# A change to a kernel

A Trainium2 kernel in raw Bass. Each change is traced through the code before it is run; then its result is given, and at the end why.

## The inputs

From the reference program:

~~~python
kernel_name = 'mk_recurrent_d1_jaxref_r4_f577cb'
_drawn_inputs = setup_inputs
def setup_inputs(seed: int=0):
    np.random.seed(seed)
    _w = jnp.asarray
    def _L0_attn_setup():
        import jax, jax.numpy as jnp
        import numpy as np
        NUM_HEADS = 16
        key = jax.random.key(seed)
        ks = jax.random.split(key, 5)
        B, S, H = (2, 512, 256)
        scale = 0.02
        return {'x': jax.random.normal(ks[0], (B, S, H), dtype=jnp.float32), 'w_qkv': jax.random.normal(ks[1], (H, 3 * H), dtype=jnp.float32) * scale, 'b_qkv': jax.random.normal(ks[2], (3 * H,), dtype=jnp.float32) * scale, 'w_out': jax.random.normal(ks[3], (H, H), dtype=jnp.float32) * scale, 'b_out': jax.random.normal(ks[4], (H,), dtype=jnp.float32) * scale}
    _L0_attn_in = _L0_attn_setup()
    def _L0_ffn_setup():
        import jax, jax.numpy as jnp
        import numpy as np
        import math
        D_IN = 256
        FEATURES = (1024, 1024, 256)
        BATCH, SEQ = (8, 512)
        def _conn_dense(kernel_bool, x):
            w = jnp.where(kernel_bool, jnp.float32(1.0), jnp.float32(-1.0))
            return x @ w
        key = jax.random.key(seed)
        kx, kk0, kk1, kk2 = jax.random.split(key, 4)
        x = jax.random.normal(kx, (BATCH, SEQ, D_IN), dtype=jnp.float32)
        k0 = jax.random.randint(kk0, (2 * D_IN, FEATURES[0]), 0, 2).astype(jnp.bool_)
        k1 = jax.random.randint(kk1, (FEATURES[0], FEATURES[1]), 0, 2).astype(jnp.bool_)
        k2 = jax.random.randint(kk2, (FEATURES[1], FEATURES[2]), 0, 2).astype(jnp.bool_)
        s0 = jnp.asarray(1.0 / math.sqrt(2 * D_IN), dtype=jnp.float32)
        s1 = jnp.asarray(1.0 / math.sqrt(FEATURES[0]), dtype=jnp.float32)
        s2 = jnp.asarray(1.0 / math.sqrt(FEATURES[1]), dtype=jnp.float32)
        return {'x': x, 'k0': k0, 'k1': k1, 'k2': k2, 's0': s0, 's1': s1, 's2': s2}
    _L0_ffn_in = _L0_ffn_setup()
    _d = {'L0_attn_x': _L0_attn_in['x'], 'L0_attn_w_qkv': _L0_attn_in['w_qkv'], 'L0_attn_b_qkv': _L0_attn_in['b_qkv'], 'L0_attn_w_out': _L0_attn_in['w_out'], 'L0_attn_b_out': _L0_attn_in['b_out'], 'L0_ffn_k0': _L0_ffn_in['k0'], 'L0_ffn_k1': _L0_ffn_in['k1'], 'L0_ffn_k2': _L0_ffn_in['k2'], 'L0_ffn_s0': _L0_ffn_in['s0'], 'L0_ffn_s1': _L0_ffn_in['s1'], 'L0_ffn_s2': _L0_ffn_in['s2']}
    _x0 = _d['L0_attn_x']
    _d['L0_attn_x'] = jax.random.normal(jax.random.fold_in(jax.random.key(seed), 1), (4, 2048, 256), dtype=_x0.dtype)
    del _x0
    return _d
def setup_inputs(seed=0):
    import zlib
    import numpy as np
    out = dict(_drawn_inputs(seed))
    spreads = {}
    factors = {'L0_attn_w_qkv': 6.412,
     'L0_attn_b_qkv': 6.394,
     'L0_attn_w_out': 4.859,
     'L0_attn_b_out': 5.461}
    for name, (base, spread) in spreads.items():
        noise = np.random.default_rng([zlib.crc32(name.encode()), seed]).standard_normal(out[name].shape)
        drawn = base * np.exp(spread * noise) if base else spread * noise
        out[name] = jnp.asarray(drawn.astype(out[name].dtype))
    for name, factor in factors.items():
        out[name] = (out[name] * factor).astype(out[name].dtype)
    return out
~~~

## The kernel

This version passes the check below. Parts that the changes do not touch are left out, as marked.

~~~python
from contextlib import ExitStack
import numpy as np
import concourse.bass as bass
from concourse import mybir
F32 = mybir.dt.float32
F32R = mybir.dt.float32r
U8 = mybir.dt.uint8
ALU = mybir.AluOpType
ACT = mybir.ActivationFunctionType
AX_X = mybir.AxisListType.X
P = 128
B, S, H = 4, 2048, 256
HEADS, HD = 16, 16
EPS = 1e-5
F0 = 1024
CHUNK = 512
TT = CHUNK // P
NCHUNK = B * S // CHUNK
CPB = S // CHUNK
KH = H // P
KF = F0 // P
GH = 4
NG = HEADS // GH
GROUPS = B * NG
GW = GH * HD
VW = 32
DMA = 16
HI, LO = 0, 1
SPLIT = 2
Q_PARTS = (HI, HI, LO)
K_PARTS = (HI, LO, HI)
PARTS = len(Q_PARTS)
DEPTH = HD * PARTS
DEPTH_MAX = DEPTH + SPLIT
HALF = P // 2
HALVES = 2
PAIRS = GH // HALVES
PIECE = 256
PIECES = B * S // PIECE
PPC = CHUNK // PIECE
# ... lines 41 to 46 stand in the diff
    def __init__(self, nc):
        self.qk = nc.dram_tensor("qk_parts", [2, B, CPB, H, SPLIT, CHUNK], F32, kind="Internal").ap()
        self.v = nc.dram_tensor("v_plain", [NCHUNK, P, TT, H], F32, kind="Internal").ap()
        self.xT = nc.dram_tensor("xn_T", [NCHUNK, P, KH, CHUNK], F32, kind="Internal").ap()
        self.gate = nc.dram_tensor("gate", [NCHUNK, P, TT, H], F32, kind="Internal").ap()
        self.oT = nc.dram_tensor("heads_T", [NCHUNK, H, CHUNK], F32, kind="Internal").ap()
        self.sums = nc.dram_tensor("sums", [NCHUNK, HEADS, CHUNK], F32, kind="Internal").ap()
        self.inv = nc.dram_tensor("inv_sums", [NCHUNK, HEADS, CHUNK], F32, kind="Internal").ap()
class Kept:
    def __init__(self, nc, ctx):
        def sb(name, shape, dt=F32):
            return ctx.enter_context(nc.sbuf_tensor("k_" + name, shape, dt))
        self.identity = sb("identity", [P, P])
        self.mask = sb("mask", [P, CHUNK])
        self.w0 = sb("w0", [P, KH, F0], F32R)
        self.w1 = sb("w1", [P, KF, F0], F32R)
        self.w2 = sb("w2", [P, KF, H], F32R)
        self.sign = sb("sign", [P, 2])
# ... lines 65 to 72 stand in the diff
            return ctx.enter_context(nc.sbuf_tensor("a_" + name, shape, dt))
        def pb(name, shape):
            return ctx.enter_context(nc.psum_tensor("a_" + name, shape, F32))
        def sem(name):
            return ctx.enter_context(nc.semaphore("a_" + name))
# ... lines 78 to 83 left out
        negative = sb("negative", [P, 2])
# ... lines 85 to 91 stand in the diff
        var = sb("var", [P, TT])
        std = sb("std", [P, TT])
        inv = sb("inv", [P, TT])
        newton = sb("newton", [P, TT])
        rstd = sb("rstd", [P, TT])
        xT = [sb(f"xT{n}", [P, KH, CHUNK]) for n in range(2)]
        xT_hi = [sb(f"xT_hi{n}", [P, KH, CHUNK], F32R) for n in range(2)]
        xT_lo = [sb(f"xT_lo{n}", [P, KH, CHUNK], F32R) for n in range(2)]
        qk_parts = [sb(f"qk_parts{n}", [P, 2 * KH, SPLIT, CHUNK], F32R) for n in range(2)]
        v_out = [sb(f"v_out{n}", [P, TT, H]) for n in range(2)]
        qk_ps = pb("qk_ps", [P, 2 * KH, CHUNK])
        v_ps = pb("v_ps", [P, VU, 2, H])
        turned = pb("turned", [P, KH, CHUNK])
        consts = sem("consts")
        scales_loaded, biases_loaded = sem("scales_loaded"), sem("biases_loaded")
        wqkv_loaded = sem("wqkv_loaded")
# ... lines 108 to 114 stand in the diff
        waited = sem("waited")
        ln_stat, ln_aggr, ln_step = sem("ln_stat"), sem("ln_aggr"), sem("ln_step")
        var_ready, std_ready = sem("var_ready"), sem("std_ready")
# ... lines 118 to 124 stand in the diff
        qk_stored = [sem(f"qk_stored{n}") for n in range(2)]
        v_stored = [sem(f"v_stored{n}") for n in range(2)]
        xT_stored = [sem(f"xT_stored{n}") for n in range(2)]
# ... lines 128 to 143 stand in the diff
            load_x(1, 1)
            sp.dma_start(k0s[:], k0.rearrange("(a k p) f -> p (a k) f", a=2, p=P)
                         .rearrange("p (a k) f -> p a k f", a=2)).then_inc(k0_loaded, DMA)
# ... lines 147 to 155 stand in the diff
            def chunk(i, half, par, left):
                b, c = i // CPB, i % CPB
# ... lines 158 to 175 stand in the diff
                sp.wait_ge(xT_stored[par], (NCHUNK // 2 + 1) * DMA)
        @block.gpsimd
        def _(pool):
            pool.memset(kept.identity[:], 0.0).then_inc(consts, 1)
# ... lines 180 to 205 stand in the diff
            pool.wait_ge(blank, K_SLOTS + CPB + 1)
            pool.memset(kept.vst[:, :, :, :, HD:HD + 1], 1.0).then_inc(blank, 1)
            pool.affine_select(out=kept.mask[:, 0:P], in_=kept.mask[:, 0:P], pattern=[[1, P]], compare_op=ALU.is_ge,
                               fill=-3.0e38, base=0, channel_multiplier=-1).then_inc(blank, 1)
        @block.tensor
# ... lines 211 to 216 stand in the diff
                                          kept.identity[:])
                    mm.then_inc(turned_ready, 1)
            products = [(k, w, part) for k in range(KH)
                        for w, part in ((wqkv_hi, xT_hi), (wqkv_hi, xT_lo), (wqkv_lo, xT_hi))]
            def chunk(i, half, par, left):
                pe.wait_ge(xT_low, (i + 1) * KH)
                for m in range(2 * KH):
                    pe.wait_ge(qk_low, i * 2 * KH + m + 1)
                    for n, (k, w, part) in enumerate(products):
                        mm = pe.matmul(qk_ps[:, m], w[:, k, m * P:(m + 1) * P], part[par][:, k, :],
                                       start=(n == 0), stop=(n == len(products) - 1))
                    mm.then_inc(qk_ready, 1)
                if left:
                    turn(i + 1, 1 - par)
                for u in range(VU):
                    pe.wait_ge(v_done, i * VU + u + 1)
                    for t in range(2):
                        at = (2 * u + t) * P
                        for n, (k, w, part) in enumerate(products):
                            mm = pe.matmul(v_ps[:, u, t], part[par][:, k, at:at + P], w[:, k, 2 * H:3 * H],
                                           start=(n == 0), stop=(n == len(products) - 1))
                    mm.then_inc(v_ready, 1)
# ... lines 239 to 245 stand in the diff
            act.dma_start(scales[:, 1:2], s1.partition_broadcast(P)).then_inc(scales_loaded, DMA)
            act.dma_start(scales[:, 2:3], s2.partition_broadcast(P)).then_inc(scales_loaded, DMA)
            with nc.allow_non_contiguous_dma(reason="one bias per partition"):
                act.dma_start(bqk[:], b_qkv[0:2 * H].rearrange("(k p) -> p k", p=P)).then_inc(biases_loaded, DMA)
            for par in range(2):
                act.sem_inc(qk_stored[par], QK_STORES * DMA)
                act.sem_inc(v_stored[par], DMA)
                act.sem_inc(xT_stored[par], DMA)
# ... lines 254 to 265 stand in the diff
                    act.wait_ge(qk_ready, i * 2 * KH + m + 1)
                    act.activation(qk_parts[par][:, m, HI, :], qk_ps[:, m], ACT.Identity,
                                   bias=bqk[:, m:m + 1]).then_inc(qk_high, 1)
# ... lines 269 to 287 stand in the diff
            def statistics(j, half, par, tokens):
                if tokens[0] == 0:
                    dve.wait_ge(x_loaded[par], (half + 1) * DMA)
# ... lines 291 to 321 left out
            def chunk(i, half, par, left):
                def low(m):
                    dve.wait_ge(qk_high, i * 2 * KH + m + 1)
                    dve.scalar_tensor_tensor(qk_parts[par][:, m, LO, :], qk_ps[:, m], bqk[:, m:m + 1],
                                             qk_parts[par][:, m, HI, :].bitcast(F32), ALU.add, ALU.subtract
                                             ).then_inc(qk_low, 1)
                ahead = left > 1
                low(0)
                if ahead:
                    statistics(i + 2, half + 1, par, (0, 1))
                low(1)
                if ahead:
                    statistics(i + 2, half + 1, par, (2, 3))
                low(2)
                if ahead:
                    variance(i + 2)
                low(3)
                if ahead:
                    deviation(i + 2)
                if left:
# ... lines 342 to 347 stand in the diff
                if j == 1:
                    split_x(0, 0)
# ... lines 350 to 363 left out
            dve.tensor_tensor(kept.gate_scale[:, 2:3], kept.gate_scale[:, 0:1], kept.gate_scale[:, 1:2],
                              ALU.mult).then_inc(signs, 1)
            dve.wait_ge(signs, 5)
            dve.tensor_scalar(kept.gate_scale[:, 2:3], kept.gate_scale[:, 2:3], scales[:, 2:3], 4.0, ALU.mult,
# ... lines 368 to 374 stand in the diff
SIG_PARTS = 8
PV_LAG, M_LEAD = 2, 21
LEAD, CATCH_UP = 14, 40
# ... lines 378 to 391 left out
STEPS = len(main_steps())
# ... lines 393 to 399 left out
def attention_events():
    steps, units = main_steps(), max_units()
    out = []
    for n in range(GROUPS):
        base = n * STEPS
        for s, (c, kb, cols, start, stop) in enumerate(steps):
# ... lines 406 to 414 left out
        for u, (pair, ib, kc, k0) in enumerate(units):
# ... lines 416 to 421 left out
        for at, c, what in ((-32, 3, "load_q"), (-31, 3, "load_k"), (-26, 2, "load_q"), (-25, 2, "load_k"),
                            (-14, 1, "load_q"), (-4, 1, "load_k"), (0, 0, "load_q"), (1, 0, "load_k"),
# ... lines 424 to 429 stand in the diff
def pieces_in_order():
    per = PPC * CPB
    last = [PPC * c + k for c in reversed(range(NCHUNK - CPB, NCHUNK)) for k in range(PPC)]
    return list(range(PIECES - per)) + last
def network_events():
# ... lines 435 to 437 left out
    for k in range(PIECES):
        if k == 0:
            spans += [("L0", 0, q, 0, 8) for q in range(USES)]
        spans += [("L1", k, q, lo, hi) for q in range(USES) for lo, hi in ((0, 11), (11, 22), (22, 32))]
# ... lines 442 to 448 stand in the diff
        t, place = places[at * len(places) // len(spans)]
# ... lines 450 to 454 left out
        if end:
            use += 1
            if kind == "L2":
                for part in range(SIG_PARTS):
                    out.append((t + 2 + part // 2, 0.3 + 2 * (part % 2), "recip", k, part))
                out.append((t + 2 + SIG_PARTS // 2, 0.6, "gate", k))
            else:
# ... lines 462 to 488 stand in the diff
    return [(what, *args) for _, _, what, *args in sorted(events, key=lambda e: e[:2])]
def banks_of(order):
    out = {}
    last = {}
    free = {"exp": list(S_POOL), "ring": list(D_POOL), "f": list(F_POOL)}
# ... lines 494 to 500 stand in the diff
            bank = free[kind].pop(0)
# ... lines 502 to 506 left out
def attend_and_combine(nc, x, b_qkv, w_out, b_out, out, scratch, kept):
# ... lines 508 to 513 left out
    banks = banks_of(order)
# ... lines 515 to 517 left out
    NROWS = HALVES * PAIRS * TT
    with ExitStack() as ctx:
        def sb(name, shape, dt=F32):
            return ctx.enter_context(nc.sbuf_tensor("b_" + name, shape, dt))
        def pb(name, shape):
# ... lines 523 to 537 stand in the diff
        u0_hi = sb("u0_hi", [P, KF, PIECE], F32R)
        u0_lo = sb("u0_lo", [P, KF, PIECE], F32R)
# ... lines 540 to 544 left out
        wo = sb("wo", [P, KH, H])
        bo = sb("bo", [P, H])
        bv = sb("bv", [P, KH])
        gate = sb("gate", [P, TT, H])
        xs = sb("xs", [P, TT, H])
        heads_T = sb("heads_T", [P, KH, CHUNK])
# ... lines 551 to 562 stand in the diff
        exp_done = sem("exp_done")
        masked = sem("masked")
        pv_done = sem("pv_done")
        out_done = sem("out_done")
        ring_ready, ring_read = sem("ring_ready"), sem("ring_read")
        neg_done = sem("neg_done")
        max_high = sem("max_high")
        max_rows = sem("max_rows")
# ... lines 571 to 584 stand in the diff
        sig_added, sig_done = sem("sig_added"), sem("sig_done")
        gate_done, gate_stored = sem("gate_done"), sem("gate_stored")
        block = ctx.enter_context(nc.Block())
        x_t, out_t = (a.rearrange("b s h -> (b s) h") for a in (x, out))
        def chunk_of(c):
            return CPB - 1 - c
        def f_bank(use):
            return ps[:, banks["F", use][0]].rearrange("p (t n) -> p t n", t=FPU)
        @block.sync
# ... lines 594 to 621 stand in the diff
                        sp.wait_ge(v_placed, (g - 1) * CPB + chunk_of(c) + 1)
                    b, gg = g // NG, g % NG
# ... lines 624 to 635 left out
                elif what == "M":
                    uses += HALVES
                elif what == "fold_bias":
# ... lines 639 to 644 stand in the diff
                        row = gg * GW + h * HD
                        sp.dma_start(scratch.oT[b * CPB + c, row:row + HD, :], sums_T[h * VW:h * VW + HD, :]
                                     ).then_inc(o_stored[c], DMA)
                    sp.dma_start(scratch.sums[b * CPB + c, gg * GH:(gg + 1) * GH, :], sums_T[HD::VW, :]
                                 ).then_inc(o_stored[c], DMA)
                elif what == "fetch":
                    e, i = arg
                    if e > 0:
                        sp.wait_ge(y_stored, e * DMA)
                    sp.wait_ge(gate_stored, (max(pieces.index(PPC * i + k) for k in range(PPC)) + 1) * DMA)
                    sp.dma_start(gate[:], scratch.gate[i]).then_inc(fetched, DMA)
# ... lines 656 to 682 stand in the diff
                    k, = arg
# ... lines 684 to 694 left out
                elif what == "load_bias":
                    sp.dma_start(wo[:], w_out.rearrange("(k p) f -> p k f", p=P)).then_inc(weights, DMA)
                    sp.dma_start(bo[:], b_out.partition_broadcast(P)).then_inc(weights, DMA)
# ... lines 698 to 707 stand in the diff
                if what == "mask":
# ... lines 709 to 752 left out
                elif what == "bias":
# ... lines 754 to 757 left out
                    pool.tensor_tensor(gated_bias[:, rows], gate[:, rows], bo[:].unsqueeze(1).to_broadcast([P, FPU, H]),
                                       ALU.mult).then_inc(gated, 1)
                    pool.wait_ge(gated, 2 * e + half + 1)
# ... lines 761 to 772 stand in the diff
                    pe.wait_ge(exp_done, count)
                elif reader == "ring":
                    pe.wait_ge(ring_read, count)
                elif reader == "f":
                    pe.wait_ge(f_read, count)
                return ps[:, bank]
            for place, (what, *arg) in enumerate(order):
# ... lines 780 to 790 left out
                elif what == "M":
# ... lines 792 to 798 left out
                    for j in range(HALVES):
                        rows = slice(j * HALF, j * HALF + DEPTH)
                        pe.matmul(outs[j], qst[rows, c, pair, i * P:(i + 1) * P],
                                  kst[rows, k_slot(kc, g % 2), pair, k1:CHUNK], start=True, stop=True
                                  ).then_inc(ring_ready, 1)
# ... lines 804 to 809 stand in the diff
                    g, s = arg
                    c, kb, cols, start, stop = steps[s]
# ... lines 812 to 853 left out
                elif what == "project":
                    e, i, half = arg
                    dst = claimed((place, 0)).rearrange("p (t h) -> p t h", h=H)
                    pe.wait_ge(scaled, KH * (e + 1))
# ... lines 858 to 866 stand in the diff
                if what == "S":
                    g, s, pair = arg
# ... lines 869 to 902 left out
        def _(dve):
# ... lines 904 to 910 left out
            for place, (what, *arg) in enumerate(order):
# ... lines 912 to 944 left out
                elif what == "fold_bias":
                    dve.wait_ge(weights, 3 * DMA)
                    dve.tensor_tensor(bo[:], filled((place, 0))[:, 0:H], bo[:], ALU.add).then_inc(ring_read, 1)
                    dve.wait_ge(ring_read, uses)
# ... lines 949 to 964 stand in the diff
        kept = Kept(nc, ctx)
# ... lines 966 to 986 left out
~~~

## The check

Each version is built for the chip and then run in the instruction-level simulator with its race detector on. The run must end, and the outputs must be finite and agree with the reference within bounds. A version can fail by a data race, a semaphore race, a deadlock, NaN or inf, wrong values, a read of memory that it has not written, or a refusal by the build. The simulator fills memory that was never written with NaN and refuses most reads of bytes that still belong to an earlier tile.

## Change 1, to the kernel above

~~~diff
--- before.py
+++ after.py
@@ -41,6 +41,7 @@
 FPU = 2
 USES = KF // FPU
 K_SLOTS = CPB + 2
+LOADED_EARLY = (3, 2)
 def k_slot(kc, par):
     return kc if kc < 2 else 2 * kc - 2 + par
 class Scratch:
@@ -65,8 +66,22 @@
         self.gate_scale = sb("gate_scale", [P, 4])
         self.kst = sb("kst", [P, K_SLOTS, PAIRS, CHUNK], F32R)
         self.vst = sb("vst", [P, CPB, TT, GH, VW])
+        self.qst = sb("qst", [P, CPB, PAIRS, CHUNK], F32R)
+        self.xf = sb("xf", [P, KH, PIECE])
+        self.q_loaded = [ctx.enter_context(nc.semaphore(f"k_q_loaded{c}")) for c in range(CPB)]
+        self.k_loaded = [ctx.enter_context(nc.semaphore(f"k_k_loaded{c}")) for c in range(CPB)]
+        self.x_loaded = ctx.enter_context(nc.semaphore("k_x_loaded"))
+def load_parts(sp, scratch, w, dst, parts, g, c, done):
+    b, gg = g // NG, g % NG
+    for r, part in enumerate(parts):
+        src = scratch.qk[w, b, c, gg * GW:(gg + 1) * GW, part]
+        src = src.rearrange("(p j d) n -> j d p n", j=HALVES, d=HD)
+        for j in range(HALVES):
+            row = j * HALF + r * HD
+            sp.dma_start(dst[row:row + HD].bitcast(F32), src[j]).then_inc(done, DMA)
 def normalise_and_project(nc, x, w_qkv, b_qkv, k0, k1, k2, s0, s1, s2, scratch, kept):
     LN_STEPS = 3
+    FIRST_LOADS = 2
     VU = TT // 2
     with ExitStack() as ctx:
         def sb(name, shape, dt=F32):
@@ -85,7 +100,7 @@
         k0s = sb("k0s", [P, 2, KH, F0], U8)
         k1s = sb("k1s", [P, KF, F0], U8)
         k2s = sb("k2s", [P, KF, H], U8)
-        w0_parts = sb("w0_parts", [P, 2, KH, F0], F32R)
+        minus_one = sb("minus_one", [P, 1])
         xs = [sb(f"xs{n}", [P, TT, H]) for n in range(2)]
         stats = sb("stats", [P, TT, 6])
         mean_var = sb("mean_var", [P, TT, 2])
@@ -108,7 +123,7 @@
         wqkv_split = sem("wqkv_split")
         k0_loaded, k1_loaded, k2_loaded = sem("k0_loaded"), sem("k1_loaded"), sem("k2_loaded")
         signs = sem("signs")
-        w0_step = sem("w0_step")
+        w0_first = sem("w0_first")
         w_ready = sem("w_ready")
         blank = sem("blank")
         x_loaded = [sem(f"x_loaded{n}") for n in range(2)]
@@ -118,7 +133,7 @@
         rstd_ready = sem("rstd_ready")
         xn_ready = sem("xn_ready")
         turned_ready = sem("turned_ready")
-        xT_high, xT_low = sem("xT_high"), sem("xT_low")
+        xT_high, xT_low, xT_copied = sem("xT_high"), sem("xT_low"), sem("xT_copied")
         qk_ready, v_ready = sem("qk_ready"), sem("v_ready")
         qk_high, qk_low = sem("qk_high"), sem("qk_low")
         v_done = sem("v_done")
@@ -128,16 +143,13 @@
         QK_STORES = 2 * KH
         block = ctx.enter_context(nc.Block())
         x_t = x.rearrange("b s h -> (b s) h")
-        def over_chunks(engine, chunk):
-            with engine.Fori(0, NCHUNK // 2 - 2) as pair:
-                for par in range(2):
-                    chunk(2 * pair + par, pair, par, 3)
-            for i in range(NCHUNK - 4, NCHUNK):
+        def over_chunks(chunk):
+            for i in range(NCHUNK):
                 chunk(i, i // 2, i % 2, NCHUNK - 1 - i)
         @block.sync
         def _(sp):
             def load_x(j, par):
-                src = x_t[bass.ds(j * CHUNK, CHUNK), :].rearrange("(t p) h -> p t h", p=P)
+                src = x_t[j * CHUNK:(j + 1) * CHUNK, :].rearrange("(t p) h -> p t h", p=P)
                 sp.dma_start(xs[par][:], src).then_inc(x_loaded[par], DMA)
             load_x(0, 0)
             sp.dma_start(wqkv[:], w_qkv.rearrange("(k p) f -> p k f", p=P)).then_inc(wqkv_loaded, DMA)
@@ -147,9 +159,8 @@
             sp.dma_start(k1s[:], k1.rearrange("(k p) f -> p k f", p=P)).then_inc(k1_loaded, DMA)
             sp.dma_start(k2s[:], k2.rearrange("(k p) f -> p k f", p=P)).then_inc(k2_loaded, DMA)
             def store_xT(j, par):
-                sp.wait_ge(xT_high, (j + 1) * KH)
-                sp.dma_start(scratch.xT[bass.ds(j, 1)].rearrange("o p k n -> p (o k) n"),
-                             xT[par][:]).then_inc(xT_stored[par], DMA)
+                sp.wait_ge(xT_copied, (j + 1) * KH)
+                sp.dma_start(scratch.xT[j], xT[par][:]).then_inc(xT_stored[par], DMA)
             sp.wait_ge(turned_ready, KH)
             load_x(2, 0)
             store_xT(0, 0)
@@ -158,18 +169,25 @@
                 for k in range(2 * KH):
                     w, ft = k // KH, k % KH
                     sp.wait_ge(qk_low, (i + 1) * 2 * KH + k + 1)
-                    dst = scratch.qk[w, bass.ds(b, 1), bass.ds(c, 1), ft * P:(ft + 1) * P]
-                    sp.dma_start(dst.rearrange("o q p s n -> p (o q s) n"),
-                                 qk_parts[par][:, k].bitcast(F32)).then_inc(qk_stored[par], DMA)
+                    dst = scratch.qk[w, b, c, ft * P:(ft + 1) * P]
+                    sp.dma_start(dst, qk_parts[par][:, k].bitcast(F32)).then_inc(qk_stored[par], DMA)
                 if left > 2:
                     sp.wait_ge(turned_ready, (i + 2) * KH)
                     load_x(i + 3, 1 - par)
+                if left == FIRST_LOADS:
+                    sp.wait_ge(xT_stored[0], 2 * DMA)
+                    sp.dma_start(kept.xf[:], scratch.xT[0, :, :, 0:PIECE]).then_inc(kept.x_loaded, DMA)
+                    for n in range(2):
+                        sp.wait_ge(qk_stored[n], 3 * QK_STORES * DMA)
+                    sp.wait_ge(blank, K_SLOTS)
+                    for c in LOADED_EARLY:
+                        load_parts(sp, scratch, 1, kept.kst[:, k_slot(c, 0)], K_PARTS, 0, c, kept.k_loaded[c])
+                        load_parts(sp, scratch, 0, kept.qst[:, c], Q_PARTS, 0, c, kept.q_loaded[c])
+                sp.wait_ge(v_done, (i + 2) * VU)
+                sp.dma_start(scratch.v[i], v_out[par][:]).then_inc(v_stored[par], DMA)
                 if left:
                     store_xT(i + 1, 1 - par)
-                sp.wait_ge(v_done, (i + 2) * VU)
-                sp.dma_start(scratch.v[bass.ds(i, 1)].rearrange("o p t h -> p (o t) h"),
-                             v_out[par][:]).then_inc(v_stored[par], DMA)
-            over_chunks(nc.sync, chunk)
+            over_chunks(chunk)
             for par in range(2):
                 sp.wait_ge(qk_stored[par], (NCHUNK // 2 + 1) * QK_STORES * DMA)
                 sp.wait_ge(v_stored[par], (NCHUNK // 2 + 1) * DMA)
@@ -180,26 +198,10 @@
             pool.wait_ge(consts, 1)
             pool.affine_select(out=kept.identity[:], in_=kept.identity[:], pattern=[[-1, P]],
                                compare_op=ALU.not_equal, fill=1.0, base=0, channel_multiplier=1).then_inc(consts, 1)
-            pool.wait_ge(xT_low, KH)
-            pool.wait_ge(k0_loaded, DMA)
-            for k in range(KH):
-                for a in range(2):
-                    pool.tensor_scalar(w0_parts[:, a, k], k0s[:, a, k], 2.0, 0.0, ALU.mult, ALU.add).then_inc(w0_step, 1)
-            pool.wait_ge(w0_step, 2 * KH)
-            for k in range(KH):
-                for half in range(2):
-                    cols = slice(half * F0 // 2, (half + 1) * F0 // 2)
-                    pool.tensor_tensor(kept.w0[:, k, cols], w0_parts[:, 0, k, cols].bitcast(F32),
-                                       w0_parts[:, 1, k, cols].bitcast(F32), ALU.subtract).then_inc(w_ready, 1)
-            pool.wait_ge(k1_loaded, DMA)
-            for k in range(KF):
-                pool.tensor_scalar(kept.w1[:, k, :], k1s[:, k, :], 2.0, -1.0, ALU.mult, ALU.add).then_inc(w_ready, 1)
-            pool.wait_ge(k2_loaded, DMA)
-            for k in range(0, KF, 4):
-                pool.tensor_scalar(kept.w2[:, k:k + 4, :], k2s[:, k:k + 4, :], 2.0, -1.0, ALU.mult, ALU.add
-                                   ).then_inc(w_ready, 1)
+            pool.memset(minus_one[:], -1.0).then_inc(consts, 1)
             for slot in range(K_SLOTS):
                 pool.memset(kept.kst[:, slot].bitcast(F32), 1.0).then_inc(blank, 1)
+            pool.wait_ge(xT_low, KH)
             for c in range(CPB):
                 pool.memset(kept.vst[:, c], 0.0).then_inc(blank, 1)
             pool.memset(kept.mask[:], 0.0).then_inc(blank, 1)
@@ -211,6 +213,8 @@
         def _(pe):
             def turn(j, par):
                 pe.wait_ge(xn_ready, (j + 1) * TT)
+                if j > 0:
+                    pe.wait_ge(xT_copied, j * KH)
                 for ft in range(KH):
                     for t in range(TT):
                         mm = pe.transpose(turned[:, ft, t * P:(t + 1) * P], xs[par][:, t, ft * P:(ft + 1) * P],
@@ -239,7 +243,7 @@
             pe.wait_ge(consts, 2)
             turn(0, 0)
             pe.wait_ge(wqkv_split, 2)
-            over_chunks(nc.tensor, chunk)
+            over_chunks(chunk)
         @block.scalar
         def _(act):
             act.dma_start(scales[:, 0:1], s0.partition_broadcast(P)).then_inc(scales_loaded, DMA)
@@ -254,12 +258,28 @@
             def std_of(j):
                 act.wait_ge(var_ready, j + 1)
                 act.activation(std[:], var[:], ACT.Sqrt).then_inc(std_ready, 1)
-            def copy_turned(j, half, par):
+            def copy_high(j, par):
+                for ft in range(KH):
+                    act.wait_ge(turned_ready, j * KH + ft + 1)
+                    act.activation(xT_hi[par][:, ft, :], turned[:, ft, :], ACT.Copy).then_inc(xT_high, 1)
+            def copy_whole(j, half, par):
                 act.wait_ge(xT_stored[par], (half + 1) * DMA)
                 for ft in range(KH):
-                    act.wait_ge(turned_ready, j * KH + ft + 1)
-                    act.activation(xT[par][:, ft, :], turned[:, ft, :], ACT.Copy)
-                    act.activation(xT_hi[par][:, ft, :], turned[:, ft, :], ACT.Copy).then_inc(xT_high, 1)
+                    act.wait_ge(xT_low, j * KH + ft + 1)
+                    act.activation(xT[par][:, ft, :], turned[:, ft, :], ACT.Copy).then_inc(xT_copied, 1)
+            def convert(n):
+                if n < KH:
+                    act.wait_ge(k0_loaded, DMA)
+                    act.activation(kept.w0[:, n, :], k0s[:, 0, n, :], ACT.Copy, scale=2.0).then_inc(w0_first, 1)
+                elif n < KH + KF:
+                    act.wait_ge(k1_loaded, DMA)
+                    act.activation(kept.w1[:, n - KH, :], k1s[:, n - KH, :], ACT.Identity, bias=minus_one[:],
+                                   scale=2.0).then_inc(w_ready, 1)
+                elif n < KH + KF + 2:
+                    act.wait_ge(k2_loaded, DMA)
+                    four = slice((n - KH - KF) * 4, (n - KH - KF + 1) * 4)
+                    act.activation(kept.w2[:, four, :], k2s[:, four, :], ACT.Identity, bias=minus_one[:],
+                                   scale=2.0).then_inc(w_ready, 1)
             def chunk(i, half, par, left):
                 act.wait_ge(qk_stored[par], (half + 1) * QK_STORES * DMA)
                 for m in range(2 * KH):
@@ -269,19 +289,25 @@
                 if left > 1:
                     std_of(i + 2)
                 if left:
-                    copy_turned(i + 1, half + par, 1 - par)
+                    copy_high(i + 1, 1 - par)
                 act.wait_ge(v_stored[par], (half + 1) * DMA)
                 for u in range(VU):
                     act.wait_ge(v_ready, i * VU + u + 1)
                     act.activation(v_out[par][:, 2 * u:2 * u + 2, :], v_ps[:, u], ACT.Copy).then_inc(v_done, 1)
+                if left:
+                    copy_whole(i + 1, half + par, 1 - par)
+                if i > 0:
+                    convert(i - 1)
             act.sem_inc(v_done, VU)
             std_of(0)
             act.wait_ge(wqkv_loaded, DMA)
             act.activation(wqkv_hi[:], wqkv[:], ACT.Copy).then_inc(wqkv_split, 1)
-            copy_turned(0, 0, 0)
+            copy_high(0, 0)
             std_of(1)
+            copy_whole(0, 0, 0)
+            act.wait_ge(consts, 3)
             act.wait_ge(biases_loaded, DMA)
-            over_chunks(nc.scalar, chunk)
+            over_chunks(chunk)
         @block.vector
         def _(dve):
             dve.sem_inc(qk_low, 2 * KH)
@@ -342,6 +368,11 @@
                     split_x(i + 1, 1 - par)
                 if ahead:
                     scaled(i + 2, par, range(TT))
+                if KH <= i < 2 * KH:
+                    k = i - KH
+                    dve.wait_ge(w0_first, k + 1)
+                    dve.scalar_tensor_tensor(kept.w0[:, k, :], k0s[:, 1, k, :], -2.0, kept.w0[:, k, :].bitcast(F32),
+                                             ALU.mult, ALU.add).then_inc(w_ready, 1)
             for j in range(2):
                 statistics(j, 0, j, range(TT))
                 variance(j)
@@ -368,7 +399,7 @@
                               ALU.mult).then_inc(signs, 1)
             dve.wait_ge(signs, 6)
             dve.tensor_scalar(kept.gate_scale[:, 3:4], kept.gate_scale[:, 2:3], -1.0, None, ALU.mult).then_inc(signs, 1)
-            over_chunks(nc.vector, chunk)
+            over_chunks(chunk)
 KB = S // P
 P_SLOTS = 4
 U_SLOTS = 2
@@ -424,6 +455,8 @@
                             (-12, 3, "load_v"), (-8, 2, "load_v"), (-5, 1, "load_v"), (-1, 0, "load_v"),
                             (-9, 3, "place_v"), (-5, 2, "place_v"), (-1, 1, "place_v"), (3, 0, "place_v")):
             if n == 0 and what != "place_v":
+                if c in LOADED_EARLY and what != "load_v":
+                    continue
                 at = min(at, -LEAD - 1)
             out.append((base + at, 3.5, what, n, c))
     return out
@@ -442,7 +475,7 @@
         if k + 1 < PIECES:
             spans += [("L0", k + 1, q, 0, 8) for q in range(USES)]
         spans += [("L2", k, 0, lo, hi) for lo, hi in ((0, 11), (11, 22), (22, 32))]
-    out = [(-LEAD - 1, 3.6, "load_x", 0), (-LEAD - 1, 3.7, "split_x", 0)]
+    out = [(-LEAD - 1, 3.7, "split_x", 0)]
     use = split = 0
     needed = {}
     for at, (kind, k, q, lo, hi) in enumerate(spans):
@@ -462,27 +495,25 @@
                 split += 1
                 needed["L1" if kind == "L0" else "L2", k] = split
     return out
-COMBINE = (("fetch", 0), ("fetch_heads", 0), ("invert", 1), ("bias", 2), ("spread", 4), ("scale", 5),
-           ("project", 8))
-COMBINE_LATE = (("fetch", 0), ("fetch_heads", 0), ("invert", 1), ("bias", 1), ("spread", 2), ("scale", 3),
-                ("project", 5))
-COMBINE_LAST = (("fetch", -8), ("bias", -6), ("fetch_heads", 0), ("invert", 0.1), ("spread", 0.2), ("scale", 0.3),
-                ("project", 0.4))
+COMBINE = (("fetch", 0), ("fetch_heads", 0), ("bias", 2), ("invert", 3), ("spread", 5), ("scale", 6), ("project", 9))
+COMBINE_LATE = (("fetch", 0), ("fetch_heads", 0), ("bias", 1), ("invert", 2), ("spread", 3), ("scale", 4),
+                ("project", 6))
+COMBINE_LAST = COMBINE_LATE[:-1] + (("project", 5),)
 def combine_events():
     out = []
     chunks = [(n * STEPS + 4, n - NG, COMBINE) for n in range(NG, GROUPS - 1)]
     base = (GROUPS - 1) * STEPS
-    chunks += [(base, NCHUNK - CPB - 1, COMBINE), (base + 11, NCHUNK - 1, COMBINE_LATE),
-               (base + 18, NCHUNK - 2, COMBINE_LATE), (base + 28, NCHUNK - 3, COMBINE_LATE),
-               (base + STEPS + PV_LAG + 1, NCHUNK - 4, COMBINE_LAST)]
+    chunks += [(base, NCHUNK - CPB - 1, COMBINE), (base + 12, NCHUNK - 1, COMBINE_LATE),
+               (base + 20, NCHUNK - 2, COMBINE_LATE), (base + 28, NCHUNK - 3, COMBINE_LATE),
+               (base + 35, NCHUNK - 4, COMBINE_LAST)]
     for e, (t, i, stages) in enumerate(chunks):
         for n, (what, gap) in enumerate(stages):
             if what in ("bias", "scale", "project"):
-                spread = 0.5 if stages is COMBINE_LAST and what != "bias" else 1
-                out += [(t + gap + spread * half, 1.0 + 0.001 * n, what, e, i, half) for half in range(2)]
+                out += [(t + gap + half, 1.0 + 0.001 * n, what, e, i, half) for half in range(2)]
             else:
                 out.append((t + gap, 3.7 + 0.001 * n, what, e, i))
-    return out
+    out += [(base + 34, 3.9, "last_weights"), (base + STEPS + PV_LAG, 1.0, "last_sums")]
+    return out + [(base + STEPS + PV_LAG, 2.0 + half, "last_project", half) for half in range(2)]
 def in_order():
     events = attention_events() + network_events() + combine_events()
     events += [(-LEAD - 1, 3.8, "load_bias"), (4, 1.0, "fold_bias")]
@@ -494,7 +525,8 @@
     counts = {"exp": 0, "ring": 0, "f": 0}
     for at, (what, *arg) in enumerate(order):
         kind, number = {"S": ("exp", HALVES), "M": ("ring", HALVES), "negmax": ("ring", 1), "fold_bias": ("ring", 1),
-                        "project": ("ring", 1), "F": ("f", 1)}.get(what, (None, 0))
+                        "project": ("ring", 1), "last_sums": ("ring", 1), "last_project": ("ring", 1),
+                        "F": ("f", 1)}.get(what, (None, 0))
         if what == "F" and arg[6] != 0:
             continue
         for k in range(number):
@@ -523,15 +555,13 @@
             return ctx.enter_context(nc.psum_tensor("b_" + name, shape, F32))
         def sem(name):
             return ctx.enter_context(nc.semaphore("b_" + name))
-        identity, mask, kst, vst = kept.identity, kept.mask, kept.kst, kept.vst
-        qst = sb("qst", [P, CPB, PAIRS, CHUNK], F32R)
+        identity, mask, kst, vst, qst, xf = kept.identity, kept.mask, kept.kst, kept.vst, kept.qst, kept.xf
         v_in = sb("v_in", [P, CPB, TT, GW])
         probs = sb("probs", [P, P_SLOTS, GH, CHUNK])
         part_max = [sb(f"part_max{n}", [P, NROWS, CPB]) for n in range(2)]
         neg_max = sb("neg_max", [P, P])
         max_parts = sb("max_parts", [NROWS, SPLIT, P], F32R)
         sums_T = sb("sums_T", [P, CHUNK])
-        xf = sb("xf", [P, KH, PIECE])
         x_hi = sb("x_hi", [P, KH, PIECE], F32R)
         x_lo = sb("x_lo", [P, KH, PIECE], F32R)
         u = sb("u", [P, U_SLOTS, FPU, PIECE])
@@ -551,12 +581,14 @@
         sums = sb("sums", [P, HEADS * CHUNK // P])
         inv = sb("inv", [P, KH, CHUNK])
         gated_bias = inv[:].rearrange("p k n -> p (k n)").rearrange("p (t h) -> p t h", h=H)
+        LAST_HEADS = (NG - 1) * GH
+        LAST_ROWS = LAST_HEADS * HD - P
+        sum_of, wo_last = xf[:, 0, 0:P], xf[:, 1, 0:H]
         bv_wide = heads_T[:, :, 0:P]
         ps = pb("ps", [P, len(S_POOL + D_POOL + F_POOL), CHUNK])
         pv_ps = pb("pv_ps", [P, CHUNK])
         padded = sem("padded")
-        q_loaded = [sem(f"q_loaded{c}") for c in range(CPB)]
-        k_loaded = [sem(f"k_loaded{c}") for c in range(CPB)]
+        q_loaded, k_loaded, x_loaded = kept.q_loaded, kept.k_loaded, kept.x_loaded
         v_loaded = [sem(f"v_loaded{c}") for c in range(CPB)]
         v_placed = sem("v_placed")
         s_ready = sem("s_ready")
@@ -571,14 +603,16 @@
         o_stored = [sem(f"o_stored{c}") for c in range(CPB)]
         O_STORES = GH + 1
         weights, bv_spread, bias_added = sem("weights"), sem("bv_spread"), sem("bias_added")
-        fetched, heads_fetched = sem("fetched"), sem("heads_fetched")
+        fetched, sums_fetched, heads_fetched = sem("fetched"), sem("sums_fetched"), sem("heads_fetched")
         FETCHES = 2
         gated, bias_done = sem("gated"), sem("bias_done")
         inverted, inv_stored, inv_spread = sem("inverted"), sem("inv_stored"), sem("inv_spread")
         PER = P // HD
         scaled = sem("scaled")
         y_gated, y_ready, y_stored = sem("y_gated"), sem("y_ready"), sem("y_stored")
-        x_loaded = sem("x_loaded")
+        last_blank, last_loaded = sem("last_blank"), sem("last_loaded")
+        last_summed, last_inverted, last_scaled = sem("last_summed"), sem("last_inverted"), sem("last_scaled")
+        last_projected, last_gated = sem("last_projected"), sem("last_gated")
         x_high, x_split = sem("x_high"), sem("x_split")
         f_ready, f_read = sem("f_ready"), sem("f_read")
         u_high, u_split = sem("u_high"), sem("u_split")
@@ -594,28 +628,20 @@
         def _(sp):
             def tokens(a, i):
                 return a[i * CHUNK:(i + 1) * CHUNK, :].rearrange("(t p) h -> p t h", p=P)
-            def load_parts(w, dst, parts, g, c, done):
-                b, gg = g // NG, g % NG
-                for r, part in enumerate(parts):
-                    src = scratch.qk[w, b, c, gg * GW:(gg + 1) * GW, part]
-                    src = src.rearrange("(p j d) n -> j d p n", j=HALVES, d=HD)
-                    for j in range(HALVES):
-                        row = j * HALF + r * HD
-                        sp.dma_start(dst[row:row + HD].bitcast(F32), src[j]).then_inc(done, DMA)
             uses = 0
             for what, *arg in order:
                 if what == "load_q":
                     g, c = arg
                     if g > 0:
                         sp.wait_ge(s_ready, (g - 1) * SCORES + (last_step[c] + 1) * GH)
-                    load_parts(0, qst[:, c], Q_PARTS, g, c, q_loaded[c])
+                    load_parts(sp, scratch, 0, qst[:, c], Q_PARTS, g, c, q_loaded[c])
                 elif what == "load_k":
                     g, c = arg
                     if c >= 2 and g > 1:
                         sp.wait_ge(s_ready, (g - 2) * SCORES + (last_key[c] + 1) * GH)
                     elif c < 2 and g > 0:
                         sp.wait_ge(s_ready, (g - 1) * SCORES + (last_key[c] + 1) * GH)
-                    load_parts(1, kst[:, k_slot(c, g % 2)], K_PARTS, g, c, k_loaded[c])
+                    load_parts(sp, scratch, 1, kst[:, k_slot(c, g % 2)], K_PARTS, g, c, k_loaded[c])
                 elif what == "load_v":
                     g, c = arg
                     if g > 0:
@@ -639,6 +665,8 @@
                     uses += 1
                 elif what == "keep":
                     g, c = arg
+                    if (g, c) == (GROUPS - 1, 0):
+                        continue
                     b, gg = g // NG, g % NG
                     sp.wait_ge(out_done, g * CPB + chunk_of(c) + 1)
                     for h in range(GH):
@@ -656,27 +684,48 @@
                     sp.dma_start(xs[:], tokens(x_t, i)).then_inc(fetched, DMA)
                 elif what == "fetch_heads":
                     e, i = arg
-                    sp.wait_ge(o_stored[i % CPB], (i // CPB + 1) * NG * O_STORES * DMA)
-                    sp.dma_start(sums[:], scratch.sums[i].rearrange("h (j n) -> (h j) n", j=P // HEADS)
-                                 ).then_inc(heads_fetched, DMA)
-                    sp.dma_start(heads_T[:], scratch.oT[i].rearrange("(k p) n -> p k n", p=P)
-                                 ).then_inc(heads_fetched, DMA)
+                    if e < NCHUNK - 1:
+                        sp.wait_ge(o_stored[i % CPB], (i // CPB + 1) * NG * O_STORES * DMA)
+                        sp.dma_start(sums[:], scratch.sums[i].rearrange("h (j n) -> (h j) n", j=P // HEADS)
+                                     ).then_inc(sums_fetched, DMA)
+                        sp.dma_start(heads_T[:], scratch.oT[i].rearrange("(k p) n -> p k n", p=P)
+                                     ).then_inc(heads_fetched, DMA)
+                    else:
+                        sp.wait_ge(o_stored[i % CPB], (GROUPS - 1) * O_STORES * DMA)
+                        sp.dma_start(sums[0:LAST_HEADS * P // HEADS],
+                                     scratch.sums[i, 0:LAST_HEADS].rearrange("h (j n) -> (h j) n", j=P // HEADS)
+                                     ).then_inc(sums_fetched, DMA)
+                        sp.dma_start(heads_T[:, 0, :], scratch.oT[i, 0:P]).then_inc(heads_fetched, DMA)
+                        sp.dma_start(heads_T[0:LAST_ROWS, 1, :], scratch.oT[i, P:P + LAST_ROWS]).then_inc(heads_fetched, DMA)
                 elif what == "invert":
                     e, i = arg
+                    n = HEADS if e < NCHUNK - 1 else LAST_HEADS
                     sp.wait_ge(inverted, e + 1)
-                    sp.dma_start(scratch.inv[i].rearrange("h (j n) -> (h j) n", j=P // HEADS), sums[:]
-                                 ).then_inc(inv_stored, DMA)
+                    sp.dma_start(scratch.inv[i, 0:n].rearrange("h (j n) -> (h j) n", j=P // HEADS),
+                                 sums[0:n * P // HEADS]).then_inc(inv_stored, DMA)
                 elif what == "spread":
                     e, i = arg
                     sp.wait_ge(inv_stored, (e + 1) * DMA)
                     sp.wait_ge(bias_done, 2 * (e + 1))
                     src = scratch.inv[i].rearrange("(k h) n -> h k n", k=KH)
                     for h in range(PER):
-                        sp.dma_start(inv[h * HD:(h + 1) * HD], src[h].partition_broadcast(HD)).then_inc(inv_spread, DMA)
+                        n = KH if e < NCHUNK - 1 or PER + h < LAST_HEADS else 1
+                        sp.dma_start(inv[h * HD:(h + 1) * HD, 0:n], src[h, 0:n].partition_broadcast(HD)
+                                     ).then_inc(inv_spread, DMA)
+                elif what == "last_weights":
+                    sp.wait_ge(last_blank, 2)
+                    for h in range(GH):
+                        row = (LAST_HEADS + h) * HD
+                        sp.dma_start(wo_last[h * VW:h * VW + HD], w_out[row:row + HD, :]).then_inc(last_loaded, DMA)
+                elif what == "last_project":
+                    half, = arg
+                    rows = slice(half * FPU, (half + 1) * FPU)
+                    sp.wait_ge(y_ready, 2 * NCHUNK + half + 1)
+                    sp.dma_start(tokens(out_t, NCHUNK - CPB)[:, rows], xs[:, rows]).then_inc(y_stored, DMA)
                 elif what == "project":
                     e, i, half = arg
                     uses += 1
-                    if half == 1:
+                    if half == 1 and e < NCHUNK - 1:
                         sp.wait_ge(y_ready, 2 * (e + 1))
                         sp.dma_start(tokens(out_t, i), xs[:]).then_inc(y_stored, DMA)
                 elif what == "load_x":
@@ -698,10 +747,10 @@
                     with nc.allow_non_contiguous_dma(reason="one bias per partition"):
                         sp.dma_start(bv[:], b_qkv[2 * H:3 * H].rearrange("(k p) -> p k", p=P)).then_inc(weights, DMA)
             for c in range(CPB):
-                sp.wait_ge(o_stored[c], GROUPS * O_STORES * DMA)
+                sp.wait_ge(o_stored[c], (GROUPS - (c == 0)) * O_STORES * DMA)
             sp.wait_ge(gate_stored, PIECES * DMA)
             sp.wait_ge(inv_stored, NCHUNK * DMA)
-            sp.wait_ge(y_stored, NCHUNK * DMA)
+            sp.wait_ge(y_stored, (NCHUNK + 1) * DMA)
         @block.gpsimd
         def _(pool):
             for what, *arg in order:
@@ -761,12 +810,18 @@
                     pool.tensor_tensor(xs[:, rows], xs[:, rows], gated_bias[:, rows], ALU.add).then_inc(bias_done, 1)
                 elif what == "scale":
                     e, i, k = arg
-                    pool.wait_ge(heads_fetched, (e + 1) * FETCHES * DMA)
+                    n = P if e < NCHUNK - 1 or k == 0 else LAST_ROWS
+                    pool.wait_ge(heads_fetched, (e + 1 + (e == NCHUNK - 1)) * DMA)
                     pool.wait_ge(inv_spread, (e + 1) * PER * DMA)
-                    pool.tensor_tensor(heads_T[:, k, :], heads_T[:, k, :], inv[:, k, :], ALU.mult).then_inc(scaled, 1)
+                    pool.tensor_tensor(heads_T[0:n, k, :], heads_T[0:n, k, :], inv[0:n, k, :], ALU.mult).then_inc(scaled, 1)
+                elif what == "last_weights":
+                    pool.memset(xf[:], 0.0).then_inc(last_blank, 1)
+                    pool.wait_ge(last_blank, 1)
+                    at = sum_of.rearrange("p (h w) -> p h w", w=VW)
+                    pool.affine_select(out=at, in_=at, pattern=[[-VW, GH], [0, VW]], compare_op=ALU.not_equal, fill=1.0,
+                                       base=-HD, channel_multiplier=1).then_inc(last_blank, 1)
         @block.tensor
         def _(pe):
-            pe.wait_ge(padded, 1)
             def claimed(use):
                 bank, reader, count = banks[use]
                 if reader == "exp":
@@ -804,6 +859,7 @@
                 elif what == "negmax":
                     g, c = arg
                     dst = claimed((place, 0))
+                    pe.wait_ge(padded, 1)
                     pe.wait_ge(neg_done, g * CPB + chunk_of(c) + 1)
                     pe.transpose(dst[:, 0:P], neg_max[:], identity[:]).then_inc(ring_ready, 1)
                 elif what == "PV":
@@ -858,9 +914,26 @@
                     for t in range(FPU):
                         at = (half * FPU + t) * P
                         for k in range(KH):
-                            mm = pe.matmul(dst[:, t], heads_T[:, k, at:at + P], wo[:, k, :],
+                            n = P if e < NCHUNK - 1 or k == 0 else LAST_ROWS
+                            mm = pe.matmul(dst[:, t], heads_T[0:n, k, at:at + P], wo[0:n, k, :],
                                            start=(k == 0), stop=(k == KH - 1))
                     mm.then_inc(ring_ready, 1)
+                elif what == "last_sums":
+                    dst = claimed((place, 0))
+                    pe.wait_ge(out_done, GROUPS * CPB)
+                    pe.wait_ge(last_blank, 2)
+                    for half in range(2):
+                        cols = slice(half * PIECE, (half + 1) * PIECE)
+                        pe.matmul(dst[:, cols], sum_of, sums_T[:, cols], start=True, stop=True).then_inc(last_summed, 1)
+                elif what == "last_project":
+                    half, = arg
+                    dst = claimed((place, 0)).rearrange("p (t h) -> p t h", h=H)
+                    pe.wait_ge(last_scaled, half + 1)
+                    pe.wait_ge(last_loaded, GH * DMA)
+                    for t in range(FPU):
+                        at = (half * FPU + t) * P
+                        mm = pe.matmul(dst[:, t], sums_T[:, at:at + P], wo_last, start=True, stop=True)
+                    mm.then_inc(last_projected, 1)
         @block.scalar
         def _(act):
             for place, (what, *arg) in enumerate(order):
@@ -949,16 +1022,36 @@
                     dve.sem_inc(bias_added, 1)
                 elif what == "invert":
                     e, i = arg
-                    dve.wait_ge(heads_fetched, (e + 1) * FETCHES * DMA)
-                    dve.reciprocal(sums[:], sums[:]).then_inc(inverted, 1)
+                    rows = slice(0, P if e < NCHUNK - 1 else LAST_HEADS * P // HEADS)
+                    dve.wait_ge(sums_fetched, (e + 1) * DMA)
+                    dve.reciprocal(sums[rows], sums[rows]).then_inc(inverted, 1)
                 elif what == "project":
                     e, i, half = arg
                     rows = slice(half * FPU, (half + 1) * FPU)
                     src = filled((place, 0)).rearrange("p (t h) -> p t h", h=H)
                     dve.wait_ge(bias_done, 2 * (e + 1))
-                    dve.tensor_tensor(gate[:, rows], src, gate[:, rows], ALU.mult).then_inc(ring_read, 1)
+                    dve.wait_ge(scaled, KH * (e + 1))
+                    dve.tensor_tensor(gated_bias[:, rows], src, gate[:, rows], ALU.mult).then_inc(ring_read, 1)
                     dve.wait_ge(ring_read, uses)
-                    dve.tensor_tensor(xs[:, rows], xs[:, rows], gate[:, rows], ALU.add).then_inc(y_ready, 1)
+                    dve.tensor_tensor(xs[:, rows], xs[:, rows], gated_bias[:, rows], ALU.add).then_inc(y_ready, 1)
+                elif what == "last_sums":
+                    src = ps[:, banks[place, 0][0]]
+                    for half in range(2):
+                        cols = slice(half * PIECE, (half + 1) * PIECE)
+                        dve.wait_ge(last_summed, 2)
+                        dve.reciprocal(heads_T[:, 0, cols], src[:, cols]).then_inc(last_inverted, 1)
+                        dve.wait_ge(last_inverted, half + 1)
+                        dve.tensor_tensor(sums_T[:, cols], sums_T[:, cols], heads_T[:, 0, cols], ALU.mult
+                                          ).then_inc(last_scaled, 1)
+                elif what == "last_project":
+                    half, = arg
+                    rows = slice(half * FPU, (half + 1) * FPU)
+                    src = ps[:, banks[place, 0][0]].rearrange("p (t h) -> p t h", h=H)
+                    dve.wait_ge(last_projected, half + 1)
+                    dve.tensor_tensor(gated_bias[:, rows], src, gate[:, rows], ALU.mult).then_inc(last_gated, 1)
+                    dve.wait_ge(last_gated, half + 1)
+                    dve.wait_ge(y_ready, 2 * NCHUNK)
+                    dve.tensor_tensor(xs[:, rows], xs[:, rows], gated_bias[:, rows], ALU.add).then_inc(y_ready, 1)
 def build(nc, a, out):
     scratch = Scratch(nc)
     with ExitStack() as ctx:
~~~

### Trace

1. Hunks in order.
   - `LOADED_EARLY`; `qst`, `xf` and the `q_loaded`, `k_loaded`, `x_loaded` semaphores move into `Kept`; `load_parts` becomes global.
   - `w0_parts` goes, `minus_one` comes; `w0_first` and `xT_copied` are new.
   - `Fori` is unrolled. SP gains early loads at `left == FIRST_LOADS` and stores V before `xT`.
   - Pool loses the sign-weight conversions. ACT gets `copy_high`, `copy_whole`, `convert`; DVE finishes `w0`; PE `turn` waits `xT_copied`.
   - Schedule: early group-0 loads and `load_x` 0 drop out; combine times move; `last_weights`, `last_sums`, `last_project` appear.
   - `padded` wait moves to `negmax`; `sums_fetched` splits from `heads_fetched`; chunk 12 projects 12 heads, then the last 4 out of `sums_T`.

2. Space in the first phase, per partition. `Kept`: 512+2048+8192+32768+8192+8+16+24576+8192+16384+2048 = 102936 B. Printed phase buffers: `k0s`, `k1s`, `k2s` 14336, `xs` 8192, `xT*` 24576, `qk_parts` 32768, `v_out` 8192; three `wqkv` copies at 6144 (declared in left-out lines) add 18432. That is 209432 B plus a few hundred, against about 208 KiB. It fits. The second phase only moves `qst` and `xf`.

3. Transposes. `turn(1)` waits `xT_copied` 2, given by `copy_whole(0,0,0)`, which waits `xT_low` 2. Could this cycle? ACT: `copy_high(0)`, `std_of(1)`, `copy_whole(0)`. DVE: statistics and variance for j=1, then `split_x(0,0)`. `std_of(1)` needs variance 1, which precedes the split. Closed. Middle: `turn(8)` wants 16, which copies 0..7 give; `copy_whole(7)` is in ACT chunk 6. Last: `turn(15)` wants 30, from the end of chunk 13. The body of `split_x` is left out, so whether it reads `turned` is not shown. If it does, `turned` is overwritten only after `xT_copied`, hence after `xT_low`.

4. `store_xT(j)` waits `xT_copied` (j+1)*2; `copy_whole(2, 1, 0)` waits `xT_stored[0]` 32, that is the seed plus store 0. V stores now come first on SP, but ACT gives `v_done` before `copy_whole`, so the orders agree.

5. Weights. `convert(i-1)` runs for n=0..14: n=0,1 fill `w0`, 2..9 fill `w1`, 10 and 11 fill `w2`. DVE at i=2,3 waits `w0_first` 1 and 2, given at the end of ACT chunks 1 and 2. The value is 2a-2b, as before. `minus_one` is covered by `consts` 3. `w_ready` now totals 12 from two engines, and no printed line waits on it.

6. Early loads at i=13. `xT_stored[0]` 32 covers chunk 0. `qk_stored[n]` 3*64 covers seed, chunks n and n+2, so chunks 2 and 3, the ones loaded. `blank` 6 covers the six `kst` memsets, issued first on Pool. Could a later Pool increment pass for a slot's? The later ones follow on the same queue, after the `xT_low` wait. Slots are 4 and 2. Skipped events match c=3,2, so each semaphore still gets 6 DMAs for group 0. `xf` takes `scratch.xT[0, :, :, 0:PIECE]`, piece 0 by `pieces_in_order`.

7. Combine buffers. `gated_bias` aliases `inv`. Pool writes it, `bias_done` precedes the `spread` DMA, `scale` reads `inv`, and DVE now writes products there. Is `inv` still being read? `dve.wait_ge(scaled, KH * (e + 1))` closes it. The next `bias` needs `fetched`, behind `y_stored`. For e=15, SP waits 15 stores; the last is at base+35 priority 1.006, before the fetch at 3.7.

8. Partial combine, e=15. `LAST_HEADS`=12, `LAST_ROWS`=64, sums rows 0..95. `spread` gives k=1 only for h<4, that is rows 0..63, and `scale` and the matmul use 64. `heads_fetched` wants 17*16: fifteen single loads plus two. `o_stored[0]` wants 15 groups, and the sixteenth is skipped. Counts agree.

9. `xf` reuse. Pool's `memset(xf)` at base+34 has no wait. Are the reads of the last piece over? The fetch at base+35 waits all 32 gates, so piece 31's gate store precedes it on SP and its split lies earlier in the order. The engine that reads `xf` is in left-out lines. No printed line shows a conflict.

10. Last heads. `sum_of` is 1 where p = 32h+16, so the product spreads each sum over its 32 rows. Pad rows of `vst` are zero, and `wo_last` is zero outside its 16 rows per head, so the extra rows add nothing. PE waits `out_done` 64; DVE waits `last_summed` 2 before it reads the bank or rewrites `sums_T`; `heads_T` is free because DVE has already waited for both `project` results. Two `start` matmuls in one bank do not accumulate; the Trainium skill's PSUM page says `first_mm` clears bits, not data. Final `y_ready` is 32, then 33 and 34; `y_stored` is 15+2 = 17.

11. Banks. `last_sums` and `last_project` count as "ring" uses but raise no `ring_read`. Can a later `claimed` wait for a count that never comes? Three such uses come at the end. With two ring banks reused in turn, the third would hang. `banks_of` keeps a reader kind per bank and `claimed` branches on "exp", "ring" and "f"; the pool sizes are left out. The hang is not shown.

12. `padded` is now awaited before the transpose of `neg_max`; what else it covers is left out. The `out` position relative to `last_sums` at base+42 is also left out; the last PV falls at base+41.

13. The printed counts and orders all agree. The riskiest printed access is DVE's product into `gated_bias` over `inv`, closed by the `scaled` wait. The open risks are the ring claim of the last projection and the `xf` memset. The forecast is a pass, with a hang as the main alternative.

Verdict before the run: it passes the check (chance of passing: 66 in 100).

### Result

The version passed the check. It also gave the right result on a Trainium2 chip.

## Why change 1 passed

A near version failed with a data race:

~~~text
RaceCondition: Single-core race (core 0)
WRITE(b_heads_T) without proper synchronization with prior op READ(b_heads_T) which is PE instruction #14913, but this WRITE is only synchronized with PE instructions through #14912.
Prior Instruction I-29214 :  PE Matmult wait:S[b_scaled]>=32 out=[dt.float32@b_ps_set+2560:[[3584, 128], [1, 256]]] in=[dt.float32@b_wo_set:[[512, 128], [1, 256]], dt.float32@b_heads_T_set+256:[[1024, 128], [1, 128]]] start_tensor_calc=True stop_tensor_calc=False tile_size=(128, 128) tile_position=(0, 0) 
[cut]
~~~

From that version to this one:

~~~diff
--- before.py
+++ after.py
@@ -499,4 +499,5 @@
 COMBINE_LATE = (("fetch", 0), ("fetch_heads", 0), ("bias", 1), ("invert", 2), ("spread", 3), ("scale", 4),
                 ("project", 6))
+COMBINE_LAST = COMBINE_LATE[:-1] + (("project", 5),)
 def combine_events():
     out = []
@@ -505,5 +506,5 @@
     chunks += [(base, NCHUNK - CPB - 1, COMBINE), (base + 12, NCHUNK - 1, COMBINE_LATE),
                (base + 20, NCHUNK - 2, COMBINE_LATE), (base + 28, NCHUNK - 3, COMBINE_LATE),
-               (base + 35, NCHUNK - 4, COMBINE_LATE)]
+               (base + 35, NCHUNK - 4, COMBINE_LAST)]
     for e, (t, i, stages) in enumerate(chunks):
         for n, (what, gap) in enumerate(stages):
~~~

The tightest place is the new write `dve.reciprocal(heads_T[:, 0, cols], src[:, cols])` in `last_sums`, because the last chunk's `project` matmuls read the same `heads_T`. The write waits `last_summed` 2, which covers only PE work issued up to the two `last_sums` matmuls. Both `project` halves must therefore come earlier in the order.

`COMBINE_LAST` does this. With gap 5 the halves sit at base+40 and base+41. `last_sums` sits at base+`STEPS`+2, or base+42 if `STEPS` is 40 (4+8+12+16 causal blocks; `main_steps` is left out).

The near version used `COMBINE_LATE` with gap 6. Half 1 then falls at base+42 with key 1.006, after `last_sums` with key 1.0. The message fits: the PE read waits `b_scaled` 32, which is `KH * 16`, and reads `heads_T` at offset 256, which is half 1, t=0, k=0. It is #14913, while the write is ordered only through #14912, likely the second `last_sums` matmul. The message as printed does not name the writing instruction; the DVE reciprocal is the only printed write of `heads_T` that comes after the last chunk's `scale`.

The deciding rule shows in the message ("only synchronized with PE instructions through #14912"): of the incrementing engine's own work, a wait covers only what precedes the increment. The Trainium skill's PSUM page adds that matmuls complete in program order.

The trace in hindsight. The deciding sentence is in step 10: "heads_T is free because DVE has already waited for both `project` results". It is true, but it was stated without comparing base+40 and base+41 with base+42, and step 13 ranked other accesses as riskier.



Step 9 (which engine reads `xf`), step 11 (ring pool sizes) and step 12 (`padded`, place of `out`) rest on left-out lines, as does the base+42 in step 12. The result settles that the ring claims do not hang and that the checker found no conflict on `xf`. Step 3's doubt whether `split_x` reads `turned` is harmless either way, as the trace says.

To carry over. When a schedule built by sorting events gives a buffer a new writer late on, compare the sort keys of the writer's event and of the buffer's last reader. A wait on one matmul's increment covers earlier matmuls, not one sorted after it.
